# A change to a kernel

A Trainium2 kernel in raw Bass. Each change is traced through the code before it is run; then its result is given, and at the end why.

## The inputs

From the reference program:

~~~python
kernel_name = 'mk_flamingo_gated_d4_seqx_r4_9e7516'
~~~

The reference program's inputs, by name, type and shape:

~~~text
x: float32 [8, 112, 1024]
ctx_4096: float32 [8, 375, 1024]
g_xattn: float32 [4]
g_ffn: float32 [4]
L0_xattn_Wq: float32 [1536, 1024]
L0_xattn_Wk: float32 [384, 1024]
L0_xattn_Wv: float32 [384, 1024]
L0_xattn_Wo: float32 [1024, 1536]
L0_ffn_qweight: int8 [1024, 1024]
L0_ffn_wparams: float32 [1024]
L0_ffn_bias: float32 [1024]
L1_xattn_Wq: float32 [1024, 1024]
L1_xattn_bq: float32 [1024]
L1_xattn_Wk: float32 [1024, 1024]
L1_xattn_bk: float32 [1024]
L1_ffn_Wq: float32 [64, 1024]
L1_ffn_Wr: float32 [48, 64]
L1_ffn_aux_keys: float32 [256, 64]
L1_ffn_aux_values: float32 [256, 1024]
L1_ffn_Wvd: float32 [64, 1024]
L1_ffn_Wvu: float32 [1024, 64]
L1_ffn_Wu1: float32 [256, 1024]
L1_ffn_bu1: float32 [256]
L1_ffn_Wu2: float32 [1, 256]
L1_ffn_bu2: float32 [1]
L1_ffn_gate_w1: float32 []
L1_ffn_gate_bias: float32 []
L1_ffn_log_rel: float32 [256]
L2_xattn_Wq: float32 [1024, 1024]
L2_xattn_Wk: float32 [1024, 256]
L2_xattn_Wv: float32 [1024, 256]
L2_xattn_Wo: float32 [1024, 1024]
L2_ffn_w_gate_up: float32 [8192, 1024]
L2_ffn_w_down: float32 [1024, 4096]
L3_xattn_affine_w: float32 [16]
L3_xattn_affine_b: float32 [1]
L3_ffn_gate_w: float32 [8, 1024]
L3_ffn_lora_A: float32 [8, 64, 1024]
L3_ffn_lora_B: float32 [8, 1024, 64]
~~~

## The kernel

This version passes the check below. Parts that the changes do not touch are left out, as marked.

~~~python
from contextlib import ExitStack
import concourse.bass as bass
from concourse import mybir
F32 = mybir.dt.float32
BF16 = mybir.dt.bfloat16
FP8 = mybir.dt.float8e4
I8 = mybir.dt.int8
U32 = mybir.dt.uint32
ALU = mybir.AluOpType
ACT = mybir.ActivationFunctionType
AX = mybir.AxisListType.X
B, Q, D = 8, 112, 1024
CTX = 375
P = 128
KC = D // P
PAIRS = B // 2
# ... lines 17 to 21 left out
class Banks:
    def __init__(self, nc, ctx):
        self.tile = [ctx.enter_context(nc.psum_tensor(f"bank{k}", [P, 512], F32)) for k in range(8)]
        self.full = [ctx.enter_context(nc.semaphore(f"bank_full{k}")) for k in range(8)]
        self.free = [ctx.enter_context(nc.semaphore(f"bank_free{k}")) for k in range(8)]
        self.used = [0] * 8
class Turns:
    def __init__(self, banks, order, rounds):
        self.banks, self.at, self.per = banks, {}, [0] * 8
        for name, k in order:
            self.at[name] = (k, self.per[k])
            self.per[k] += 1
        self.start = list(banks.used)
        for k in range(8):
            banks.used[k] += rounds * self.per[k]
    def tile(self, name):
        return self.banks.tile[self.at[name][0]]
    def full(self, name):
        return self.banks.full[self.at[name][0]]
    def free(self, name):
        return self.banks.free[self.at[name][0]]
    def count(self, name, turn):
        k, n = self.at[name]
        return turn * self.per[k] + (self.start[k] + n + 1)
class Scope:
    def __init__(self, nc, ctx, stage):
        self.nc, self.ctx, self.stage = nc, ctx, stage
        self.sems = []
        ctx.callback(self.clear)
    def sb(self, name, shape, dt=F32):
        return self.ctx.enter_context(self.nc.sbuf_tensor(f"{self.stage}_{name}", shape, dt))
    def sem(self, name):
        self.sems.append(self.nc.alloc_semaphore(f"{self.stage}_{name}"))
        return self.sems[-1]
# ... lines 56 to 59 left out
class Consts:
    def __init__(self, nc, ctx):
        s = Scope(nc, ctx, "const")
        self.ident = s.sb("ident", [P, P])
        self.identb = s.sb("identb", [P, P], BF16)
        self.gates = s.sb("gates", [P, 8])
def rows(v, n):
    return v.rearrange("(a d) -> a d", a=1).broadcast_to([n, v.shape[0]])
def fold(w):
    return w.rearrange("(k p) n -> p k n", p=P)
def setup(nc, C, banks, g_xattn, g_ffn, masks):
    with ExitStack() as ctx:
# ... lines 72 to 88 left out
        def _(pe):
            for k in range(8):
                pe.sem_inc(banks.free[k], 1)
def stream_x(sp, x, x_in, x_out, x_loaded, x_done, x_stored):
    for s in range(2):
        sp.dma_start(x[:, s, :], x_in[s]).then_inc(x_loaded[s], 16)
    def store(b, p, s):
        sp.wait_ge(x_done, b + 1)
        sp.dma_start(x_out[b], x[:, s, :]).then_inc(x_stored[s], 16)
        sp.wait_ge(x_stored[s], p * 16 + 16)
    with sp.Fori(0, PAIRS - 1) as p:
        for s in range(2):
            store(p * 2 + s, p, s)
            sp.dma_start(x[:, s, :], x_in[p * 2 + (s + 2)]).then_inc(x_loaded[s], 16)
    for s in range(2):
        store(B - 2 + s, PAIRS - 1, s)
class Norm:
    def __init__(self, s, n):
        self.stats = s.sb("ln_stats", [Q, n, 2, 6])
        self.mv = s.sb("ln_mv", [Q, n, 2])
        self.std = s.sb("ln_std", [Q, n, 1])
        self.rstd = s.sb("ln_rstd", [Q, n, 1])
        self.var_ready = s.sem("var_ready")
        self.std_ready = s.sem("std_ready")
# ... lines 113 to 121 left out
        act.activation(self.std[:, i, :], self.std[:, i, :], ACT.Sqrt).then_inc(self.std_ready, 1)
    def scale(self, dve, x, z, i, b):
        dve.wait_ge(self.std_ready, b + 1)
# ... lines 125 to 130 stand in the diff
    dve.scalar_tensor_tensor(out=out, in0=rest, scalar=-(n + 1.0), in1=out, op0=ALU.mult, op1=ALU.add)
    dve.drain()
# ... lines 133 to 136 left out
def quantised_ffn(nc, C, banks, gate, x_in, x_out, qweightT, wparams, bias):
    QMAX = 127.0
    with ExitStack() as ctx:
        s_ = Scope(nc, ctx, "qffn")
# ... lines 141 to 143 left out
        bi = s_.sb("bias", [Q, D])
# ... lines 145 to 160 left out
        turns = Turns(banks, [(("T", s), s) for s in range(2)]
# ... lines 162 to 164 left out
        def _(sp):
            sp.dma_start(w8[:].bitcast(U32), fold(qweightT)).then_inc(w_loaded, 16)
            sp.dma_start(wp[:], rows(wparams, Q)).then_inc(rows_loaded, 16)
            sp.dma_start(bi[:], rows(bias, Q)).then_inc(rows_loaded, 16)
            stream_x(sp, x, x_in, x_out, x_loaded, x_done, x_stored)
        @block.vector
        def _(dve):
            dve.wait_ge(w_loaded, 16)
            dve.tensor_copy(w[:, 0:KC // 2, :], w8[:, 0:KC // 2, :]).then_inc(w_cast, 1)
            with dve.Fori(0, PAIRS) as p:
# ... lines 175 to 188 left out
                for s in range(2):
                    dve.drain()
                    dve.tensor_scalar(q[:, s, :], z[:, s, :], MAGIC, QMAX, ALU.subtract, ALU.min).then_inc(q_ready, 1)
# ... lines 192 to 233 left out
        def _(pool):
            pool.wait_ge(rows_loaded, 32)
            gp = C.gates[0:Q, gate:gate + 1]
# ... lines 237 to 246 left out
def turn_rows(pe, C, turns, src, name, s, p, n=2):
# ... lines 248 to 261 left out
def project(pe, turns, lhsT, w, name, s, p, n=2):
    for h in range(n):
        t = (name, s, h)
        pe.wait_ge(turns.free(t), turns.count(t, p))
        for k in range(w.shape[1]):
# ... lines 267 to 273 stand in the diff
        wq, wk = s_.sb("wq", [P, KC, D]), s_.sb("wk", [P, KC, D])
        bq, bk = s_.sb("bq", [Q, D]), s_.sb("bk", [P, KC])
        x, z = s_.sb("x", [Q, 2, D]), s_.sb("z", [Q, 2, D])
        zT, qT, tT = (s_.sb(n, [P, 2, KC, Q]) for n in ("zT", "qT", "tT"))
        q, t_ = s_.sb("q", [Q, 2, D]), z
        cT, cN = s_.sb("ctxT", [P, 2, KC, CTX]), s_.sb("ctx", [CT, 2, CTILES, D])
# ... lines 280 to 285 stand in the diff
        x_stored = [s_.sem(f"x_stored{i}") for i in range(2)]
        ctx_loaded = [s_.sem(f"ctx_loaded{i}") for i in range(2)]
# ... lines 288 to 296 left out
        turns = Turns(banks, order, PAIRS)
        block = ctx.enter_context(nc.Block())
        @block.sync
        def _(sp):
            sp.dma_start(wq[:], fold(A["L1_xattn_WqT"])).then_inc(wq_loaded, 16)
            sp.dma_start(wk[:], fold(A["L1_xattn_Wk"])).then_inc(wk_loaded, 16)
            stream_x(sp, x, x_in, x_out, x_loaded, x_done, x_stored)
        @block.gpsimd
        def _(pool):
            pool.dma_start(bq[:], rows(A["L1_xattn_bq"], Q)).then_inc(b_loaded, 16)
# ... lines 307 to 312 stand in the diff
        @block.tensor
        def _(pe):
# ... lines 315 to 317 left out
            with pe.Fori(0, PAIRS) as p:
# ... lines 319 to 333 left out
                for s in range(2):
                    t = ("S", s, 0)
                    pe.wait_ge(tT_ready, p * 2 + (s + 1))
                    pe.wait_ge(ctx_loaded[s], p * 32 + 32)
# ... lines 338 to 361 left out
        def _(act):
            with act.Fori(0, PAIRS) as p:
                for s in range(2):
# ... lines 365 to 372 stand in the diff
                    t = ("S", s, 0)
                    act.wait_ge(max_ready, p * 2 + (s + 1))
                    act.activation(pr[:, s, :], turns.tile(t)[0:Q, 0:CTX], ACT.Exp, bias=nmax[:, s, :], scale=SCALE,
# ... lines 376 to 385 stand in the diff
                    dve.wait_ge(x_loaded[s], p * 16 + 16)
                    norm.statistics(dve, x[:, s, :], s)
# ... lines 388 to 393 stand in the diff
                        dve.wait_ge(turns.full(t), turns.count(t, p))
# ... lines 395 to 400 stand in the diff
                        dve.tensor_copy(t_[:, s, h * 512:(h + 1) * 512], turns.tile(t)[0:Q, :]).then_inc(turns.free(t), 1)
                    dve.drain().then_inc(t_ready, 1)
                for s in range(2):
# ... lines 404 to 408 left out
                    dve.tensor_tensor(total[:, s, :], nmax[:, s, :], qbk[:, s, :], ALU.subtract)
                    dve.drain()
                    dve.tensor_scalar(nmax[:, s, :], total[:, s, :], qbk[:, s, :], SCALE, ALU.add, ALU.mult).then_inc(max_ready, 1)
                for s in range(2):
# ... lines 413 to 419 left out
                    dve.tensor_scalar(coef[:, s, :], coef[:, s, :], C.gates[0:Q, gate:gate + 1], None, ALU.mult)
# ... lines 421 to 430 left out
def memory_ffn(nc, C, banks, gate, x_in, x_out, A):
    BOT, RDIM, NSLOT, HU = 64, 48, 256, 256
    TAU_LOW, TAU_HIGH, EARLY_EXIT = 0.5, 2.0, 0.05
    with ExitStack() as ctx:
        s_ = Scope(nc, ctx, "mem")
# ... lines 436 to 463 left out
        prep = Turns(banks, [("lsum", 0), ("rk", 1), ("av", 2)], 1)
        turns = Turns(banks, [(("zT", s, h), 2 * s + h) for s in range(2) for h in range(2)]
# ... lines 466 to 475 left out
        def _(sp):
            with sp.Fori(0, PAIRS) as p:
                for s in range(2):
                    sp.wait_ge(pre_free[s], p + 1)
                    sp.dma_start(x[:, s, :], x_in[p * 2 + s]).then_inc(pre_loaded[s], 16)
            for s in range(2):
                sp.wait_ge(pre_free[s], PAIRS + 1)
            stream_x(sp, x, x_in, x_out, x_loaded, x_done, x_stored)
# ... lines 484 to 554 left out
        def _(act):
# ... lines 556 to 561 left out
            with act.Fori(0, PAIRS) as p:
                act.wait_ge(pre_var, p + 1)
                act.activation(log_var[:], var_z[:], ACT.Ln, bias=1.0).then_inc(pre_log, 1)
            with act.Fori(0, PAIRS) as p:
# ... lines 566 to 573 left out
                for c in range(2):
                    act.activation(hidT[:, c, :], turns.tile("hid")[:, c * 2 * Q:(c + 1) * 2 * Q], ACT.Gelu_apprx_tanh,
                                   bias=bu1[:, c:c + 1])
# ... lines 577 to 581 left out
                for s in range(2):
                    act.wait_ge(max_ready, p * 2 + (s + 1))
                    act.activation(w[:, s, :], attn[:, s, :], ACT.Exp, bias=nmax[:, s:s + 1], accum_out=rsum[:, s:s + 1])
                    act.drain().then_inc(w_ready, 1)
                act.activation(log_var[:], var_z[:], ACT.Ln, bias=1.0)
                act.wait_ge(turns.full("learned"), turns.count("learned", p))
                act.activation(learned[:], turns.tile("learned")[0:Q, 0:2], ACT.Sigmoid, bias=bu2[:]).then_inc(turns.free("learned"), 1)
                act.drain().then_inc(sig_ready, 1)
                act.wait_ge(un_ready, p + 1)
                act.activation(coef[:], unsure[:], ACT.Sigmoid, bias=gbias[:], scale=gw1[:]).then_inc(gate_ready, 1)
# ... lines 592 to 595 left out
        def _(dve):
            for s in range(2):
                dve.sem_inc(pre_free[s], 1)
# ... lines 599 to 617 left out
            dve.sem_inc(lsum_ready, 1)
            dve.wait_ge(prep.full("lsum"), prep.count("lsum", 0))
            dve.tensor_scalar(rmean[:], prep.tile("lsum")[0:Q, 0:1], 1.0 / (B * Q), 1e-6, ALU.mult, ALU.add)\
# ... lines 621 to 624 left out
            gc = C.gates[0:Q, gate:gate + 1]
            with dve.Fori(0, PAIRS) as p:
# ... lines 627 to 636 left out
                for s in range(2):
# ... lines 638 to 646 left out
                    dve.match_replace(left[:, s, :], best[:, s, :], route[:, s, :], -3e38)
# ... lines 648 to 667 left out
                dve.tensor_scalar(unsure[:], unsure[:], TAU_LOW, 1.0 / (TAU_HIGH - TAU_LOW), ALU.subtract, ALU.mult)
# ... lines 669 to 686 left out
def experts_ffn(nc, C, banks, gate, x_in, x_out, A):
    NE, RANK = 8, 64
    R = NE * RANK
    with ExitStack() as ctx:
        s_ = Scope(nc, ctx, "moe")
# ... lines 692 to 695 left out
        place, placef = s_.sb("place", [Q, 2, 8], U32), s_.sb("placef", [Q, 2, 8])
# ... lines 697 to 705 left out
        turns = Turns(banks, [(("zT", s, i), 4 * s + i) for s in range(2) for i in range(2)]
                      + [((n, s), 4 * s + i) for n, i in (("gate", 2), ("h", 3)) for s in range(2)]
# ... lines 708 to 712 left out
        def _(sp):
            stream_x(sp, x, x_in, x_out, x_loaded, x_done, x_stored)
# ... lines 715 to 721 left out
        def _(pe):
            pe.wait_ge(w_loaded, 16 * len(weights))
            with pe.Fori(0, PAIRS) as p:
# ... lines 725 to 727 left out
                for s in range(2):
                    pe.wait_ge(zT_ready, p * 2 + (s + 1))
                    for name, w, n in (("gate", gT, NE), ("h", aT, R)):
# ... lines 731 to 742 left out
        def _(act):
            with act.Fori(0, PAIRS) as p:
# ... lines 745 to 748 left out
                for s in range(2):
                    t = ("gate", s)
                    act.wait_ge(max_ready, p * 2 + (s + 1))
                    act.activation(prob[:, s, :], turns.tile(t)[0:Q, 0:NE], ACT.Exp, bias=nmax[:, s:s + 1]).then_inc(turns.free(t), 1)
# ... lines 753 to 756 left out
        def _(dve):
            dve.wait_ge(numbered, 1)
            gc = C.gates[0:Q, gate:gate + 1]
            with dve.Fori(0, PAIRS) as p:
# ... lines 761 to 765 left out
                for s in range(2):
                    t = ("gate", s)
                    dve.wait_ge(turns.full(t), turns.count(t, p))
                    dve.tensor_reduce(nmax[:, s:s + 1], turns.tile(t)[0:Q, 0:NE], AX, ALU.max, negate=True).then_inc(max_ready, 1)
                for s in range(2):
# ... lines 771 to 779 left out
                    dve.max_index(place[:, s, :], best[:, s, :], prob[:, s, :])
# ... lines 781 to 794 left out
                    dve.tensor_tensor(h[:, s, :].rearrange("q (e r) -> q e r", e=NE),
                                      turns.tile(t)[0:Q, :].rearrange("q (e r) -> q e r", e=NE),
                                      w8[:, s, :].unsqueeze(2).broadcast_to([Q, NE, RANK]), ALU.mult).then_inc(turns.free(t), 1)
# ... lines 798 to 805 left out
def latent_attention(nc, C, banks, gate, x_in, x_out, A, nearest):
# ... lines 807 to 813 left out
    with ExitStack() as ctx:
        s_ = Scope(nc, ctx, "latent")
# ... lines 816 to 820 left out
        q, qT = s_.sb("q", [Q, DQ]), s_.sb("qT", [HD, H, Q])
        pr, pT = s_.sb("probs", [Q, 2, S]), s_.sb("probsT", [P, 2, 4, Q])
# ... lines 823 to 838 stand in the diff
            s_.sem(n) for n in ("max_ready", "probs_ready", "pT_ready", "heads_done", "o_ready", "oT_ready", "y_ready", "x_done"))
        groups = ([("v", i) for i in range(CTILES)] + [("zT", 0, i) for i in range(2)] + [("v", 3)]
# ... lines 841 to 850 left out
        turns = Turns(banks, order, B)
        block = ctx.enter_context(nc.Block())
        @block.sync
        def _(sp):
            def load_x(b, s):
                sp.dma_start(x[:, s, :], x_in[b]).then_inc(x_loaded[s], 16)
# ... lines 857 to 866 stand in the diff
                    load_x(p * 2 + s, s)
# ... lines 868 to 879 stand in the diff
            pool.dma_start(wo[:], fold(A["L0_xattn_WoT"])).then_inc(wo_loaded, 16)
            with pool.Fori(0, PAIRS) as p:
# ... lines 882 to 885 left out
        def _(pe):
# ... lines 887 to 892 left out
            def sequence(b):
                pe.wait_ge(ctx_loaded, b * 16 + 16)
# ... lines 895 to 951 left out
                pe.wait_ge(wo_loaded, 16)
                for i in range(2):
# ... lines 954 to 995 stand in the diff
                              turns.tile(("qT", i))[0:HD, 0:4 * Q].rearrange("p (j q) -> p j q", j=4))
                        act.drain().then_inc(qT_ready, 1)
                    for h in range(H):
                        t = ("S", h)
                        act.wait_ge(max_ready, b * H + (h + 1))
                        if h >= 2:
                            act.wait_ge(turns.full(("pT", h - 2)), turns.count(("pT", h - 2), b))
# ... lines 1003 to 1011 stand in the diff
                    act.drain().then_inc(oT_ready, 1)
                    for i in range(2):
                        empty(("y", i), y[:, i * 512:(i + 1) * 512], turns.tile(("y", i))[0:Q, :],
                              scale=C.gates[0:Q, gate:gate + 1])
                    act.drain().then_inc(y_ready, 1)
                    act.wait_ge(x_done, b + 1)
                    act.dma_start(x_out[b], x[:, s, :]).then_inc(x_stored[s], 16)
# ... lines 1019 to 1050 stand in the diff
                            t = ("S", h)
                            dve.wait_ge(turns.full(t), turns.count(t, b))
                            dve.tensor_reduce(nmax[:, h:h + 1], turns.tile(t)[0:Q, 0:S], AX, ALU.max, negate=True)\
# ... lines 1054 to 1068 left out
                        if h >= 0 and h % G == G - 1:
# ... lines 1070 to 1074 left out
                            dve.tensor_tensor(o[:, g * G * HD:(g + 1) * G * HD].rearrange("q (h d) -> q h d", h=G),
                                              turns.tile(t)[0:Q, 0:G * HD].rearrange("q (h d) -> q h d", h=G),
                                              rsum[:, g * G:(g + 1) * G].unsqueeze(2).broadcast_to([Q, G, HD]), ALU.mult)\
                               .then_inc(turns.free(t), 1)
                            dve.drain().then_inc(o_ready, 1)
def grouped_attention(nc, C, banks, gate, x_in, x_out, A, wall, scales, codes):
# ... lines 1081 to 1083 left out
    with ExitStack() as ctx:
        s_ = Scope(nc, ctx, "grouped")
# ... lines 1086 to 1104 left out
        ctx_loaded = [s_.sem(f"ctx_loaded{i}") for i in range(2)]
# ... lines 1106 to 1125 left out
        turns = Turns(banks, order, B)
# ... lines 1127 to 1130 left out
        def every(eng, sequence):
            with eng.Fori(0, PAIRS - 1) as p:
# ... lines 1133 to 1137 left out
        def _(sp):
            sp.dma_start(wk[:], fold(A["L2_xattn_Wk"])).then_inc(wkv_loaded, 16)
            sp.dma_start(cT[:, 0], A["ctxT"][0].rearrange("(k p) n -> p k n", p=P)).then_inc(ctx_loaded[0], 16)
            sp.dma_start(wv[:], fold(A["L2_xattn_Wv"])).then_inc(wkv_loaded, 16)
            for s in range(2):
                sp.dma_start(x[:, s, :], x_in[s]).then_inc(x_loaded[s], 16)
            sp.dma_start(wq[:], fold(A["L2_xattn_Wq"])).then_inc(wq_loaded, 16)
            sp.dma_start(cT[:, 1], A["ctxT"][1].rearrange("(k p) n -> p k n", p=P)).then_inc(ctx_loaded[1], 16)
            sp.dma_start(wo[:], fold(A["L2_xattn_Wo"])).then_inc(wo_loaded, 16)
            def sequence(p, s, last):
                for n in range(3):
                    slot, turn, u = unit(p, s, n)
                    sp.wait_ge(code_ready, p * 6 + (3 * s + n + 1))
                    sp.dma_start(codes[u], code[:, slot, :].bitcast(U32)).then_inc(code_stored[slot], 16)
                    sp.dma_start(scales[u], scale[:, slot, :]).then_inc(code_stored[slot], 16)
                more = not isinstance(p, int)
                if more:
                    sp.wait_ge(ctx_free[s], p + 1)
                    sp.dma_start(cT[:, s], A["ctxT"][p * 2 + (s + 2)].rearrange("(k p) n -> p k n", p=P)).then_inc(ctx_loaded[s], 16)
                sp.wait_ge(x_done, p * 2 + (s + 1))
                sp.dma_start(x_out[p * 2 + s], x[:, s, :]).then_inc(x_stored[s], 16)
                sp.wait_ge(x_stored[s], p * 16 + 16)
                if more:
                    sp.dma_start(x[:, s, :], x_in[p * 2 + (s + 2)]).then_inc(x_loaded[s], 16)
# ... lines 1162 to 1165 left out
        def _(pe):
# ... lines 1167 to 1181 left out
            with pe.Fori(0, PAIRS) as p:
                for s in range(2):
                    b = p * 2 + s
                    pe.wait_ge(ctx_loaded[s], p * 16 + 16)
# ... lines 1186 to 1244 left out
        def _(act):
            for i in range(2):
                act.sem_inc(code_stored[i], 32)
            norm.root(act, 0, 0)
            def sequence(p, s, last):
                b = p * 2 + s
                def coded(n, first, last):
                    slot, turn, _ = unit(p, s, n)
                    if first == 0:
                        act.wait_ge(code_stored[slot], turn * 32 + 32)
                    for i in range(first, last):
                        t = ("w", n, i)
                        act.wait_ge(turns.full(t), turns.count(t, b))
                        act.sem_inc(passed, 1)
                        o = code[:, slot, :].rearrange("p (k i c) -> p k i c", i=4, c=P)[:, :, i, :] if n < 2 else \
                            code[:, slot, i * D:(i + 1) * D].rearrange("p (k c) -> p k c", c=P)
# ... lines 1261 to 1284 left out
                act.sem_inc(ctx_free[s], 1)
# ... lines 1286 to 1301 left out
                for m in range(QUADS + 2):
                    if m < QUADS:
                        for j in range(4):
# ... lines 1305 to 1309 left out
                            act.activation(pr[:, m % 3, j, :], turns.tile(t)[0:Q, 0:CTX], ACT.Exp, bias=nmax[:, m, j:j + 1],
# ... lines 1311 to 1321 left out
        def _(pool):
            for i in range(2):
                pool.dma_start(raw[:, i], wall[i]).then_inc(raw_loaded[i], 16)
            def sequence(p, s, last):
                b = p * 2 + s
                for n in range(3):
# ... lines 1328 to 1330 left out
                    slot, _, u = unit(p + after // 6, after // 3 % 2, after % 3)
                    pool.wait_ge(raw_free, p * 6 + (3 * s + n + 1))
                    pool.dma_start(raw[:, slot], wall[u]).then_inc(raw_loaded[slot], 16)
                for m in range(QUADS):
                    pool.wait_ge(sum_ready, b * QUADS + (m + 1))
                    pool.sem_inc(passed, 1)
# ... lines 1337 to 1341 left out
        def _(dve):
            def rounding(p, s, n):
                slot, turn, _ = unit(p, s, n)
                m = 4 if n < 2 else 1
                sc, rs = scale[:, slot, 0:m], rscale[:, slot, 0:m]
                dve.wait_ge(raw_loaded[slot], turn * 16 + 16)
                dve.wait_ge(code_stored[slot], turn * 32 + 32)
                dve.tensor_reduce(sc, raw[:, slot, :].rearrange("p (r w) -> p r w", r=m), AX, ALU.max, apply_absolute_value=True)
# ... lines 1350 to 1355 left out
                for i in range(4):
                    v = raw[:, slot, i * D:(i + 1) * D]
                    dve.tensor_scalar(v, v, rscale[:, slot, i % m:i % m + 1], MAGIC, ALU.mult, ALU.add)
                dve.drain()
                for i in range(4):
# ... lines 1361 to 1363 left out
                    op = dve.tensor_scalar(rounded[:, i % 2, :], raw[:, slot, i * D:(i + 1) * D], MAGIC, 7.0, ALU.subtract, ALU.min)
# ... lines 1365 to 1373 left out
            def sequence(p, s, last):
# ... lines 1375 to 1402 left out
                for i in range(2):
# ... lines 1404 to 1406 left out
                    dve.scalar_tensor_tensor(out=x[:, s, c], in0=turns.tile(t)[0:Q, :], scalar=C.gates[0:Q, gate:gate + 1],
# ... lines 1408 to 1410 left out
def hadamard_ffn(nc, C, banks, gate, x_in, x_out, A, scales, codes):
# ... lines 1412 to 1414 left out
    with ExitStack() as ctx:
        s_ = Scope(nc, ctx, "ffn")
# ... lines 1417 to 1450 left out
        def _(sp):
# ... lines 1452 to 1457 left out
            sp.dma_start(wd[:].bitcast(U32), codes[16:24].rearrange("u p w -> p u w")).then_inc(w_loaded, 16)
            stream_x(sp, x, x_in, x_out, x_loaded, x_done, x_stored)
        @block.tensor
        def _(pe):
# ... lines 1462 to 1469 left out
            with pe.Fori(0, PAIRS) as p:
# ... lines 1471 to 1484 left out
                for j in range(16):
                    for name, u0 in (("g", 0), ("u", 8)):
                        t = (name, j)
                        pe.wait_ge(turns.free(t), turns.count(t, p))
                        pe.sem_inc(passed, 1)
# ... lines 1490 to 1505 left out
                for s in range(2):
# ... lines 1507 to 1515 left out
                    for i in range(2):
                        t = ("y", s, i)
                        pe.wait_ge(turns.free(t), turns.count(t, p))
                        pe.sem_inc(passed, 1)
# ... lines 1520 to 1524 left out
        def _(act):
            for i in range(2):
                t = ("sd", i)
                act.wait_ge(prep.full(t), prep.count(t, 0))
                act.activation(sdb[:, i * 512:(i + 1) * 512], prep.tile(t)[0:Q, :], ACT.Copy,
                               scale=C.gates[0:Q, gate:gate + 1]).then_inc(prep.free(t), 1)
# ... lines 1531 to 1576 left out
        def _(dve):
            dve.wait_ge(w_loaded, 16 * 8)
            dve.wait_ge(sdb_ready, 1)
            def integers(dst, src, m, scale, rscale, unit):
# ... lines 1581 to 1592 left out
                return dve.tensor_scalar(dst, src, MAGIC, 7.0, ALU.subtract, ALU.min)
            with dve.Fori(0, PAIRS) as p:
# ... lines 1595 to 1603 left out
                both = sxb[:].unsqueeze(1).broadcast_to([P, 2, N2])
# ... lines 1605 to 1620 left out
                for s in range(2):
                    for i in range(8):
# ... lines 1623 to 1630 left out
                        dve.tensor_tensor(o[:, :, 1], a[:, :, 0], t1, ALU.subtract).then_inc(turns.free(t), 1)
                    dve.drain().then_inc(sum_ready, 1)
                    for k in range(1, 5):
                        src, dst = (ha, hb) if k % 2 else (hb, ha)
                        (a, b), (c, d) = half(src[:], k), half(dst[:], k)
                        if k > 1:
                            dve.drain()
                            dve.wait_ge(diff_ready, (p * 2 + s) * 4 + (k - 1))
                            dve.sem_inc(sum_ready, 1)
                        sa, sb, sc = (v[:].rearrange("q (m two c) -> q m two c", two=2, c=P << k) for v in (src, src, dst))
                        dve.tensor_tensor(sc[:, :, 0], sa[:, :, 0], sb[:, :, 1], ALU.add)
                        for l in range(1 << k):
                            dve.tensor_tensor(d[:, :, l, SPLIT:P], a[:, :, l, SPLIT:P], b[:, :, l, SPLIT:P], ALU.subtract)
# ... lines 1644 to 1659 left out
def gather_points(nc, C, banks, gate, x_in, x_out, A, nearest):
    K, R, AR = 16, Q // 16, KC * Q // 16
    U = 2 * K
    with ExitStack() as ctx:
        s_ = Scope(nc, ctx, "points")
# ... lines 1665 to 1667 left out
        bias, count, eights = s_.sb("bias", [P, 1]), s_.sb("count", [P, 1]), s_.sb("eights", [P, KC])
        idx = s_.sb("idx", [P, 2, KC, K], U32)
# ... lines 1670 to 1690 left out
        for u in range(U + 2):
# ... lines 1692 to 1697 left out
            if u >= 2 and (u - 2) % 4 == 3:
                steps.append(("turn", (u - 2) // 4))
# ... lines 1700 to 1712 left out
        turns = Turns(banks, order, PAIRS)
        block = ctx.enter_context(nc.Block())
        @block.sync
        def _(sp):
            sp.dma_start(wcol[:], A["L3_xattn_affine_w"]).then_inc(consts_loaded, 16)
            sp.dma_start(sel[:], A["row_mask"]).then_inc(consts_loaded, 16)
            sp.dma_start(bias[:], rows(A["L3_xattn_affine_b"], P)).then_inc(consts_loaded, 16)
            sp.dma_start(count[:], A["count"]).then_inc(consts_loaded, 16)
            sp.dma_start(eights[:], rows(A["eights"], P)).then_inc(consts_loaded, 16)
            for s in range(2):
                sp.dma_start(x[:, s, :], x_in[s]).then_inc(x_loaded[s], 16)
            def sequence(p, s):
# ... lines 1725 to 1731 left out
                sp.dma_start(x_out[b], x[:, s, :]).then_inc(x_stored[s], 16)
                sp.wait_ge(x_stored[s], p * 16 + 16)
            with sp.Fori(0, PAIRS - 1) as p:
                for s in range(2):
                    sequence(p, s)
                    sp.dma_start(x[:, s, :], x_in[p * 2 + (s + 2)]).then_inc(x_loaded[s], 16)
# ... lines 1738 to 1740 left out
        def _(pool):
            with pool.Fori(0, PAIRS) as p:
                for s in range(2):
                    pool.wait_ge(idx_used, p * 2 + (s + 1))
                    pool.dma_start(idx[:, s], nearest[p * 2 + s]).then_inc(idx_loaded[s], 16)
        @block.tensor
        def _(pe):
            pe.wait_ge(wsel_ready, 1)
            with pe.Fori(0, PAIRS) as p:
                for name, i in steps:
                    if name == "spread":
# ... lines 1752 to 1754 left out
                        for h in range(2):
                            t = (name, i, h)
                            pe.wait_ge(turns.free(t), turns.count(t, p))
                            for j in range(4):
                                mm = pe.matmul(turns.tile(t)[:, j * P:(j + 1) * P], lob[:, s, 4 * h + j, k:k + 1].broadcast_to([P, P]),
# ... lines 1760 to 1779 left out
                    elif name == "turn":
# ... lines 1781 to 1783 left out
                        pe.sem_inc(passed, 1)
# ... lines 1785 to 1797 left out
        def _(act):
            with act.Fori(0, PAIRS) as p:
                norm.root(act, 0, p * 2)
                for name, i in steps:
# ... lines 1802 to 1811 left out
                    elif name == "turn":
# ... lines 1813 to 1819 left out
        def _(dve):
            dve.sem_inc(idx_used, 2)
            dve.wait_ge(consts_loaded, 80)
            dve.tensor_scalar(wsel[:], sel[:], wcol[:], None, ALU.mult).then_inc(wsel_ready, 1)
            def indices(p, s):
                dve.wait_ge(idx_loaded[s], p * 16 + 16)
                dve.tensor_copy(point[:, s], idx[:, s]).then_inc(idx_used, 1)
                dve.drain()
                dve.tensor_scalar(hi[:, s], point[:, s], 63.5, 1.0 / P, ALU.subtract, ALU.mult)
                dve.drain()
                dve.tensor_scalar(hi[:, s], hi[:, s], MAGIC, MAGIC, ALU.add, ALU.subtract)
# ... lines 1831 to 1833 left out
                dve.tensor_tensor(mask[:, s].rearrange("p t k a -> p (t k) a"),
                                  hi[:, s].rearrange("p t k -> p (t k)").unsqueeze(2).broadcast_to([P, KC * K, KC]),
                                  eights[:].unsqueeze(1).broadcast_to([P, KC * K, KC]), ALU.is_equal)
            def points(p, s):
                norm.scale(dve, x[:, s, :], z[:, s, :], s, p * 2 + s).then_inc(z_ready, 1)
            def split(p, s):
                t = ("table", s)
                dve.wait_ge(turns.full(t), turns.count(t, p))
                dve.tensor_scalar(table[:, s], turns.tile(t)[:, 0:AR], bias[:], None, ALU.add).then_inc(turns.free(t), 1)
# ... lines 1843 to 1845 left out
                dve.tensor_tensor(rest[:, s], table[:, s], part[0][:, s], ALU.subtract)
# ... lines 1847 to 1849 left out
                dve.tensor_tensor(part[2][:, s], rest[:, s], part[1][:, s], ALU.subtract)
                dve.drain().then_inc(table_ready, 1)
            def keep(p, i):
                t, s, k = ("look", i), i // K, i % K
                dve.wait_ge(turns.full(t), turns.count(t, p))
                dve.tensor_tensor(kept[:, i % 2], turns.tile(t)[:, 0:KC * AR].rearrange("p (t a r) -> p t a r", t=KC, a=KC),
                                  mask[:, s, :, k, :].unsqueeze(3).broadcast_to([P, KC, KC, R]), ALU.mult).then_inc(turns.free(t), 1)
# ... lines 1857 to 1859 left out
            def update(p, s):
                for h in range(2):
# ... lines 1862 to 1864 left out
                    op = dve.scalar_tensor_tensor(out=xs, in0=turns.tile(t)[0:Q, :].rearrange("f (j q) -> f j q", j=4),
                                                  scalar=C.gates[0:Q, gate:gate + 1], in1=xs, op0=ALU.mult, op1=ALU.add)
                    op.then_inc(turns.free(t), 1)
                dve.drain().then_inc(x_done, 1)
            with dve.Fori(0, PAIRS) as p:
# ... lines 1870 to 1873 left out
                points(p, 0)
                split(p, 0)
                for i in range(U + 1):
# ... lines 1877 to 1879 left out
                    if i == 8:
                        points(p, 1)
# ... lines 1882 to 1898 left out
def layout(a):
# ... lines 1900 to 1910 left out
    out["planes"] = a["ctx_4096"][:, 0:2].reshape(B, 2 * D)
    out["points"] = a["ctx_4096"][:, 0:2].reshape(B, 2, KC, P).transpose(0, 3, 1, 2)
# ... lines 1913 to 1931 left out
def program(nc, A, x_in, x_out, only=None):
    with ExitStack() as ctx:
        banks = Banks(nc, ctx)
        C = Consts(nc, ctx)
        setup(nc, C, banks, A["g_xattn"], A["g_ffn"], A)
        def dram(name, shape, dt=F32):
            return nc.dram_tensor(name, shape, dt, kind="Internal").ap()
        stages = {
# ... lines 1940 to 1946 stand in the diff
            "knn": lambda i, o: gather_points(nc, C, banks, 3, i, o, A, idx),
            "moe": lambda i, o: experts_ffn(nc, C, banks, 7, i, o, A),
        }
        idx = dram("nearest", (B, P, KC, 16), U32)
        scales, codes = dram("scales", (24, P, 4)), dram("codes", (24, P, 1024), U32)
        if only:
            idx = A["nearest_in"] if only == "knn" else idx
            if only == "ffn":
                scales, codes = A["scales_in"], A["codes_in"]
            stages[only](x_in, x_out)
            return
        now = x_in
        for n, (name, stage) in enumerate(stages.items()):
            then = x_out if n == len(stages) - 1 else dram(f"x_after_{name}", (B, Q, D))
            stage(now, then)
            now = then
def kernel(**inputs):
# ... lines 1964 to 1968 left out
    A = {n: nc.dram_tensor(n, v.shape, mybir.dt.from_np(v.dtype), kind="ExternalInput").ap() for n, v in arrays.items()}
    out = nc.dram_tensor("x_final", (B, Q, D), F32, kind="ExternalOutput").ap()
    program(nc, A, A["x"], out)
    return run_bass_kernel_spmd(nc, [arrays], core_ids=[0]).results[0]["x_final"]
~~~

## The check

Each version is built for the chip and then run in the instruction-level simulator with its race detector on. The run must end, and the outputs must be finite and agree with the reference within bounds. A version can fail by a data race, a semaphore race, a deadlock, NaN or inf, wrong values, a read of memory that it has not written, or a refusal by the build. The simulator fills memory that was never written with NaN and refuses most reads of bytes that still belong to an earlier tile.

## Change 1, to the kernel above

~~~diff
--- before.py
+++ after.py
@@ -125,6 +125,65 @@
         dve.reciprocal(self.rstd[:, i, :], self.std[:, i, :])
         dve.drain()
         return dve.tensor_scalar(z, x, self.mv[:, i, 0:1], self.rstd[:, i, :], ALU.subtract, ALU.mult)
+class Nearest:
+    def __init__(self, s, tiles, slots, ranks, A):
+        self.tiles, self.slots, self.ranks, self.A = tiles, slots, ranks, A
+        n = len(tiles)
+        self.xy, self.here = s.sb("xy", [P, slots, 2, D]), s.sb("here", [P, slots, 2, KC])
+        self.near, self.far = s.sb("near", [P, slots, D]), s.sb("far", [P, slots, D])
+        self.top, self.rank = s.sb("top", [P, 2, 8]), s.sb("rank", [P, n, 2, 8], U32)
+        self.xy_loaded = [s.sem(f"xy_loaded{i}") for i in range(slots)]
+        self.xy_free, self.here_ready, self.sq_ready, self.sq_free, self.rank_ready, self.rank_stored = (
+            s.sem(n) for n in ("xy_free", "here_ready", "sq_ready", "sq_free", "rank_ready", "rank_stored"))
+    def credits(self, dve):
+        dve.sem_inc(self.xy_free, self.slots)
+        dve.sem_inc(self.sq_free, self.slots)
+        dve.sem_inc(self.rank_stored, 16)
+    def load(self, sp, b, slot):
+        sp.wait_ge(self.xy_free, b + 1)
+        sp.dma_start(self.xy[:, slot], self.A["planes"][b].rearrange("(a n) -> a n", a=1).broadcast_to([P, 2 * D])
+                     .rearrange("p (c n) -> p c n", c=2)).then_inc(self.xy_loaded[slot], 16)
+        sp.dma_start(self.here[:, slot], self.A["points"][b]).then_inc(self.xy_loaded[slot], 16)
+    def begin(self, dve, b, slot, turn):
+        dve.wait_ge(self.xy_loaded[slot], turn * 32 + 32)
+        dve.tensor_scalar(self.here[:, slot], self.here[:, slot], -1.0, None, ALU.mult).then_inc(self.here_ready, 1)
+    def squares(self, act, b, slot, i):
+        n, t = len(self.tiles), self.tiles[i]
+        k = (slot * n + i) % self.slots
+        if i == 0:
+            act.wait_ge(self.here_ready, b + 1)
+        act.wait_ge(self.sq_free, b * n + (i + 1))
+        act.activation(self.near[:, k], self.xy[:, slot, 0], ACT.Square, bias=self.here[:, slot, 0, t:t + 1])
+        act.activation(self.far[:, k], self.xy[:, slot, 1], ACT.Square, bias=self.here[:, slot, 1, t:t + 1])\
+           .then_inc(self.sq_ready, 1)
+    def sort(self, dve, b, slot, i):
+        n = len(self.tiles)
+        k = (slot * n + i) % self.slots
+        near, far, top = self.near[:, k], self.far[:, k], self.top
+        dve.wait_ge(self.sq_ready, b * n + (i + 1))
+        if i == 0:
+            dve.wait_ge(self.rank_stored, b * 16 + 16)
+        dve.scalar_tensor_tensor(out=near, in0=near, scalar=-1.0, in1=far, op0=ALU.mult, op1=ALU.subtract)
+        dve.drain()
+        dve.max(top[:, 0, :], near)
+        dve.drain()
+        dve.max_index(self.rank[:, i, 0, :], top[:, 0, :], near)
+        dve.match_replace(far, top[:, 0, :], near, -3e38)
+        dve.drain()
+        dve.max(top[:, 1, :], far)
+        dve.drain()
+        dve.max_index(self.rank[:, i, 1, :], top[:, 1, :], far)
+        dve.drain().then_inc(self.sq_free, 1)
+        if i == n - 1:
+            dve.sem_inc(self.xy_free, 1)
+            dve.sem_inc(self.rank_ready, 1)
+    def store(self, eng, b):
+        t0, n = self.tiles[0], len(self.tiles)
+        eng.wait_ge(self.rank_ready, b + 1)
+        eng.dma_start(self.ranks[b][:, t0:t0 + n, :].rearrange("p t k -> p (t k)"), self.rank[:].rearrange("p t a k -> p (t a k)"))\
+           .then_inc(self.rank_stored, 16)
+    def stored(self, eng):
+        eng.wait_ge(self.rank_stored, 16 * B + 16)
 def divide(dve, out, rest, n):
     dve.tensor_scalar(rest, out, 1.0 / n, None, ALU.mult)
     dve.drain()
@@ -267,7 +326,7 @@
             mm = pe.matmul(turns.tile(t)[0:Q, :], lhsT[:, k, :], w[:, k, h * 512:(h + 1) * 512],
                            start=(k == 0), stop=(k == w.shape[1] - 1))
         mm.then_inc(turns.full(t), 1)
-def plain_attention(nc, C, banks, gate, x_in, x_out, A):
+def plain_attention(nc, C, banks, gate, x_in, x_out, A, nearest):
     SCALE = float(D) ** -0.5
     with ExitStack() as ctx:
         s_ = Scope(nc, ctx, "plain")
@@ -280,6 +339,7 @@
         pr, pT = s_.sb("probs", [Q, 2, CTX]), s_.sb("probsT", [CT, 2, CTILES, Q])
         nmax, rsum, coef = (s_.sb(n, [Q, 2, 1]) for n in ("nmax", "rsum", "coef"))
         qbk, total = s_.sb("qbk", [Q, 2, 1]), s_.sb("total", [Q, 2, 1])
+        points = Nearest(s_, [4, 5, 6, 7], 2, nearest, A)
         norm = Norm(s_, 2)
         wq_loaded, wk_loaded, b_loaded = s_.sem("wq_loaded"), s_.sem("wk_loaded"), s_.sem("b_loaded")
         x_loaded = [s_.sem(f"x_loaded{i}") for i in range(2)]
@@ -307,6 +367,8 @@
             pool.dma_start(bk[:], A["L1_xattn_bk"]).then_inc(b_loaded, 16)
             with pool.Fori(0, PAIRS) as p:
                 for s in range(2):
+                    points.load(pool, p * 2 + s, s)
+                for s in range(2):
                     pool.wait_ge(ctx_free[s], p + 1)
                     pool.dma_start(cT[:, s], A["ctxT"][p * 2 + s].rearrange("(k p) n -> p k n", p=P)).then_inc(ctx_loaded[s], 16)
                     pool.dma_start(cN[:, s], A["ctx_4096"][p * 2 + s].rearrange("(t p) n -> p t n", p=CT)).then_inc(ctx_loaded[s], 16)
@@ -365,8 +427,12 @@
                     norm.root(act, s, p * 2 + s)
                 for s in range(2):
                     copy_turned(act, turns, zT[:, s], "zT", s, p, zT_ready)
+                for i in range(4):
+                    points.squares(act, p * 2, 0, i)
                 for s in range(2):
                     copy_turned(act, turns, qT[:, s], "qT", s, p, qT_ready)
+                for i in range(4):
+                    points.squares(act, p * 2 + 1, 1, i)
                 for s in range(2):
                     copy_turned(act, turns, tT[:, s], "tT", s, p, tT_ready)
                 for s in range(2):
@@ -376,10 +442,14 @@
                                    accum_out=rsum[:, s, :])
                     act.drain().then_inc(turns.free(t), 1)
                     act.drain().then_inc(probs_ready, 1)
+                for s in range(2):
+                    points.store(act, p * 2 + s)
+            points.stored(act)
         @block.vector
         def _(dve):
             for s in range(2):
                 dve.sem_inc(ctx_free[s], 1)
+            points.credits(dve)
             dve.wait_ge(b_loaded, 32)
             with dve.Fori(0, PAIRS) as p:
                 for s in range(2):
@@ -388,6 +458,10 @@
                 for s in range(2):
                     norm.scale(dve, x[:, s, :], z[:, s, :], s, p * 2 + s).then_inc(z_ready, 1)
                 for s in range(2):
+                    points.begin(dve, p * 2 + s, s, p)
+                for s in range(2):
+                    for i in range(2):
+                        points.sort(dve, p * 2, 0, 2 * s + i)
                     for h in range(2):
                         t = ("q", s, h)
                         c = slice(h * 512, (h + 1) * 512)
@@ -395,6 +469,8 @@
                         dve.tensor_tensor(q[:, s, c], turns.tile(t)[0:Q, :], bq[:, c], ALU.add).then_inc(turns.free(t), 1)
                     dve.drain().then_inc(q_ready, 1)
                 for s in range(2):
+                    for i in range(2):
+                        points.sort(dve, p * 2 + 1, 1, 2 * s + i)
                     for h in range(2):
                         t = ("t", s, h)
                         dve.wait_ge(turns.full(t), turns.count(t, p))
@@ -823,16 +899,12 @@
         o, oT = q, s_.sb("oT", [P, OC, Q])
         y = z
         nmax, rsum = s_.sb("nmax", [Q, H]), s_.sb("rsum", [Q, H])
-        xy, here = s_.sb("xy", [P, 2, D]), s_.sb("here", [P, 2, KC])
-        near, far = s_.sb("near", [P, D]), s_.sb("far", [P, D])
-        top, rank = s_.sb("top", [P, 2, 8]), s_.sb("rank", [P, KC, 2, 8], U32)
+        points = Nearest(s_, [0, 1, 2, 3], 1, nearest, A)
         norm = Norm(s_, 1)
         wk_loaded, wv_loaded, wq_loaded, wo_loaded = (s_.sem(n) for n in ("wk_loaded", "wv_loaded", "wq_loaded", "wo_loaded"))
         x_loaded = [s_.sem(f"x_loaded{i}") for i in range(2)]
         x_stored = [s_.sem(f"x_stored{i}") for i in range(2)]
-        hT_free, ctx_loaded, xy_free, xy_loaded = (s_.sem(n) for n in ("hT_free", "ctx_loaded", "xy_free", "xy_loaded"))
-        here_ready, sq_ready, sq_free, rank_ready, rank_stored = (
-            s_.sem(n) for n in ("here_ready", "sq_ready", "sq_free", "rank_ready", "rank_stored"))
+        hT_free, ctx_loaded = s_.sem("hT_free"), s_.sem("ctx_loaded")
         z_ready, zT_ready, v_ready, kT_ready, q_ready, qT_ready = (
             s_.sem(n) for n in ("z_ready", "zT_ready", "v_ready", "kT_ready", "q_ready", "qT_ready"))
         max_ready, probs_ready, pT_ready, heads_done, o_ready, oT_ready, y_ready, x_done = (
@@ -857,10 +929,7 @@
             def load_rest(b):
                 sp.wait_ge(hT_free, b + 1)
                 sp.dma_start(hT[:, :, 0:CTX], A["ctxT"][b].rearrange("(k p) n -> p k n", p=P)).then_inc(ctx_loaded, 16)
-                sp.wait_ge(xy_free, b + 1)
-                sp.dma_start(xy[:], A["planes"][b].rearrange("(a n) -> a n", a=1).broadcast_to([P, 2 * D])
-                             .rearrange("p (c n) -> p c n", c=2)).then_inc(xy_loaded, 16)
-                sp.dma_start(here[:], A["points"][b]).then_inc(xy_loaded, 16)
+                points.load(sp, b, 0)
             with sp.Fori(0, PAIRS) as p:
                 for s in range(2):
                     sp.wait_ge(x_stored[s], p * 16 + 16)
@@ -868,12 +937,11 @@
                     load_rest(p * 2 + s)
             for s in range(2):
                 sp.wait_ge(x_stored[s], 16 * PAIRS + 16)
-            sp.wait_ge(rank_stored, 16 * B + 16)
+            points.stored(sp)
         @block.gpsimd
         def _(pool):
             for s in range(2):
                 pool.sem_inc(x_stored[s], 16)
-            pool.sem_inc(rank_stored, 16)
             pool.dma_start(wv[:], fold(A["L0_xattn_WvT"])).then_inc(wv_loaded, 16)
             pool.dma_start(wk[:], fold(A["L0_xattn_WkT"])).then_inc(wk_loaded, 16)
             pool.dma_start(wq[:], fold(A["L0_xattn_WqT"])).then_inc(wq_loaded, 16)
@@ -954,42 +1022,30 @@
                     fill(("y", i), b, lambda k: oT[:, k, :], lambda k: wo[:, k, i * 512:(i + 1) * 512], Q, 512, OC)
             with pe.Fori(0, B) as b:
                 sequence(b)
-        def squares(act, t):
-            act.activation(near[:], xy[:, 0, :], ACT.Square, bias=here[:, 0, t:t + 1])
-            act.activation(far[:], xy[:, 1, :], ACT.Square, bias=here[:, 1, t:t + 1]).then_inc(sq_ready, 1)
         @block.scalar
         def _(act):
             with act.Fori(0, PAIRS) as p:
                 for s in range(2):
                     b = p * 2 + s
-                    tile = 0
-                    def distances():
-                        nonlocal tile
-                        if tile == 0:
-                            act.wait_ge(here_ready, b + 1)
-                        act.wait_ge(sq_free, b * KC + (tile + 1))
-                        squares(act, tile)
-                        tile += 1
                     def empty(t, dst, src, scale=1.0):
                         act.wait_ge(turns.full(t), turns.count(t, b))
                         act.activation(dst, src, ACT.Copy, scale=scale).then_inc(turns.free(t), 1)
                     norm.root(act, 0, b)
                     for i in range(CTILES):
                         empty(("v", i), v[0:CT, i, :], turns.tile(("v", i))[0:CT, 0:DK])
-                        if i < 2:
-                            distances()
+                        if i == 1:
+                            points.squares(act, b, 0, 0)
                     copy_turned(act, turns, hT[:, :, CTX:S], "zT", 0, b, zT_ready)
                     empty(("v", 3), v[0:Q, 3, :], turns.tile(("v", 3))[0:Q, 0:DK])
                     act.drain().then_inc(v_ready, 1)
                     for i in range(KV):
                         empty(("k", i), kT[:, i, :], turns.tile(("k", i))[0:HD, 0:S])
-                        distances()
+                        if i < 3:
+                            points.squares(act, b, 0, i + 1)
                     act.drain().then_inc(kT_ready, 1)
                     for i in range(3):
                         empty(("q", i), q[:, i * 512:(i + 1) * 512], turns.tile(("q", i))[0:Q, :], scale=SCALE)
                         act.drain().then_inc(q_ready, 1)
-                        if i < 2:
-                            distances()
                     act.sem_inc(hT_free, 1)
                     for i in range(4):
                         empty(("qT", i), qT[:, 4 * i:4 * i + 4, :],
@@ -1003,9 +1059,7 @@
                         act.activation(pr[:, h % 2, :], turns.tile(t)[0:Q, 0:S], ACT.Exp, bias=nmax[:, h:h + 1],
                                        accum_out=rsum[:, h:h + 1]).then_inc(turns.free(t), 1)
                         act.drain().then_inc(probs_ready, 1)
-                    act.wait_ge(rank_ready, b + 1)
-                    act.dma_start(nearest[b].rearrange("p t k -> p (t k)"), rank[:].rearrange("p t a k -> p (t a k)"))\
-                       .then_inc(rank_stored, 16)
+                    points.store(act, b)
                     for i in range(3):
                         empty(("oT", i), oT[:, 4 * i:4 * i + 4, :],
                               turns.tile(("oT", i))[:, 0:4 * Q].rearrange("p (j q) -> p j q", j=4))
@@ -1019,32 +1073,16 @@
         @block.vector
         def _(dve):
             dve.sem_inc(hT_free, 1)
-            dve.sem_inc(xy_free, 1)
-            dve.sem_inc(sq_free, 1)
+            points.credits(dve)
             with dve.Fori(0, PAIRS) as p:
                 for s in range(2):
                     b = p * 2 + s
                     dve.wait_ge(x_loaded[s], p * 16 + 16)
                     norm.statistics(dve, x[:, s, :], 0)
                     norm.scale(dve, x[:, s, :], z[:], 0, b).then_inc(z_ready, 1)
-                    dve.wait_ge(xy_loaded, b * 32 + 32)
-                    dve.tensor_scalar(here[:], here[:], -1.0, None, ALU.mult).then_inc(here_ready, 1)
-                    dve.wait_ge(rank_stored, b * 16 + 16)
-                    for t in range(KC):
-                        dve.wait_ge(sq_ready, b * KC + (t + 1))
-                        dve.scalar_tensor_tensor(out=near[:], in0=near[:], scalar=-1.0, in1=far[:], op0=ALU.mult, op1=ALU.subtract)
-                        dve.drain()
-                        dve.max(top[:, 0, :], near[:])
-                        dve.drain()
-                        dve.max_index(rank[:, t, 0, :], top[:, 0, :], near[:])
-                        dve.match_replace(far[:], top[:, 0, :], near[:], -3e38)
-                        dve.drain()
-                        dve.max(top[:, 1, :], far[:])
-                        dve.drain()
-                        dve.max_index(rank[:, t, 1, :], top[:, 1, :], far[:])
-                        dve.drain().then_inc(sq_free, 1)
-                    dve.sem_inc(xy_free, 1)
-                    dve.sem_inc(rank_ready, 1)
+                    points.begin(dve, b, 0, b)
+                    for i in range(4):
+                        points.sort(dve, b, 0, i)
                     for step in range(H + 3):
                         h = step
                         if h < H:
@@ -1940,7 +1978,7 @@
             "a0": lambda i, o: latent_attention(nc, C, banks, 0, i, o, A, idx),
             "qffn": lambda i, o: quantised_ffn(nc, C, banks, 4, i, o, A["L0_ffn_qweightT"], A["L0_ffn_wparams"],
                                                A["L0_ffn_bias"]),
-            "a1": lambda i, o: plain_attention(nc, C, banks, 1, i, o, A),
+            "a1": lambda i, o: plain_attention(nc, C, banks, 1, i, o, A, idx),
             "mem": lambda i, o: memory_ffn(nc, C, banks, 5, i, o, A),
             "a2": lambda i, o: grouped_attention(nc, C, banks, 2, i, o, A, A["L2_weights"], scales, codes),
             "ffn": lambda i, o: hadamard_ffn(nc, C, banks, 6, i, o, A, scales, codes),
~~~

### Trace

1. Inventory.
- Hunk 1 adds `Nearest`: `xy`, `here`, `near`, `far` with `slots` copies, `top` and `rank` with one copy each, and the semaphores `xy_loaded[slot]`, `xy_free`, `here_ready`, `sq_ready`, `sq_free`, `rank_ready`, `rank_stored`.
- Hunks 2 and 3 give `plain_attention` the argument `nearest` and `Nearest(s_, [4, 5, 6, 7], 2, nearest, A)`.
- Hunk 4 puts two `points.load` calls ahead of the context loads on the pool queue.
- Hunks 5 and 6 put `squares` between the ScalarE copies, two `store` calls at the end of each pair, and `stored` after the loop.
- Hunks 7 to 9 put `credits`, two `begin` calls and eight `sort` calls on VectorE.
- The latent hunks replace the in-line search by `Nearest(s_, [0, 1, 2, 3], 1, nearest, A)`. The 16 credit moves from pool to VectorE, and squares go from eight to four per sequence.
- The last hunk passes `idx` to `a1`.

2. Latent stage, counts. `credits` gives `xy_free` 1, `sq_free` 1, `rank_stored` 16. With n=4 and slots=1, `k` is always 0. For b=0, i=0 the square waits `sq_free >= 1` and passes; i=1 waits 2, which the drain ending sort 0 supplies. For b=3, i=2 the wait is 15, which is 1 plus 14 finished sorts, so the previous reader is done. For b=7, i=3 it is 32, which is 1 plus 31. `begin(dve, b, 0, b)` waits `xy_loaded[0] >= b*32+32`, matching two DMAs of 16 per sequence. Both of those DMAs must land for the full count, since the next load waits for `xy_free`. The counts agree.

3. Latent stage, order. Can the single `rank` block VectorE? Sort b, i=0 waits `rank_stored >= b*16+16`. At b=0 the credit of 16 meets it. At b=1 it needs 32, so store 0 is needed. ScalarE issues `points.store(act, b)` in sequence b-1, after its heads, and VectorE has passed the heads of b-1 by the time it reaches sorts of b. ScalarE is free to reach that store. The four squares of b sit in the v and k copies, before any `max_ready` wait of b, so the sorts of b also get their inputs. The removed pool credit has its replacement in `credits`, and `points.stored(sp)` waits 144 = 16 + 8*16. This stage runs through.

4. Operands. `near` and `far` are [P, 1024] F32 SBUF slices starting at partition 0, so the two SBUF inputs of `scalar_tensor_tensor` share a start quadrant. `match_replace(far, top, near)` writes `far` after the subtraction has drained. `max_index` writes `rank` in U32. `ranks[b][:, 4:8, :]` has t step 16 and k step 1, so merging to 64 elements is regular, matching `rank` [P, 4, 2, 8] = 64 elements. The two stages write disjoint t ranges of `nearest`, together covering 0 to 7 before `knn` reads them.

5. Space in the plain stage. `wq` and `wk` take 65536 bytes per partition, `bq` 4096, `bk` 32, `x` and `z` 16384, three turned tiles 21504, `q` 8192, `cT` 24000. With CT=125 and CTILES=3 (from CTX=375), `cN` takes 24576 and `pT` 2688; `pr` takes 3000. That is 170008. The new tiles add 16384 + 128 + 8192 + 8192 + 64 + 256 = 33216, giving 203224. The constants add 800, and statistics and scalars a few hundred. The Trainium skill, in "SBUF — State Buffer", leaves about 208 KiB usable, 212992 bytes. The margin is over 8 KB, so the printed tiles fit.

6. Plain stage, `xy` and `near` slots. `xy_free` starts at 2: loads b=0 and b=1 wait 1 and 2 and pass. Load b=2 waits 3, given by the end of the sorts of b=0, which owned slot 0. Load b=7 waits 8 = 2 + 6, so sequence 5, the same slot, is over. For squares, m = b*4+i waits `sq_free >= m+1`, which is 2 plus m-1 finished sorts; buffer m%2 was last read by sort m-2, so it is free. `here` in slot s is negated only after `xy_loaded[s] >= p*32+32`, and ScalarE waits `here_ready >= b+1`. No race here.

7. Plain stage, `rank`. This tile is `[P, n, 2, 8]`, with no slot dimension, although slots is 2. What does sort b=1 need? `if i == 0: dve.wait_ge(self.rank_stored, b * 16 + 16)` with b=1 needs 32. `credits` gives 16. The rest must come from `store` of b=0: `.then_inc(self.rank_stored, 16)`, on the ScalarE queue. The question is where that DMA stands.

8. ScalarE's order in pair p=0: roots, zT copies, squares of b=0, qT copies, squares of b=1, tT copies, then for each s `act.wait_ge(max_ready, p * 2 + (s + 1))` with the exponential, and only then `for s in range(2): points.store(act, p * 2 + s)`. Store 0 therefore stands behind the tT copies and `max_ready >= 2`.

9. VectorE's order in pair p=0: statistics, scale, both begins. At s=0, sorts b=0 i=0 and i=1, then the q additions; at s=1, sorts b=0 i=2 and i=3, then q again. The four sorts finish, since squares 0 to 3 of b=0 stand before the qT copies and depend only on `sq_free` and `here_ready`. `rank_ready` becomes 1. Next comes the t loop, whose s=0 begins with `points.sort(dve, 1, 1, 0)`. It first waits `sq_ready >= 5`. ScalarE gets there after the qT copies: both `q_ready` increments precede this point, so square 5 issues with `sq_free` at 6. Then VectorE waits `rank_stored >= 32` while the value is 16.

10. Can ScalarE get past? The t copies and `dve.drain().then_inc(t_ready, 1)` come after this sort on VectorE, and so does the only printed increment of `max_ready`, `dve.tensor_scalar(nmax...).then_inc(max_ready, 1)`. ScalarE needs `max_ready` of 1 and then 2 before the store. VectorE needs the store before it can reach either increment. Both queues are in order. The cycle is VectorE on `rank_stored`, ScalarE on the tT bank or `max_ready`, back to VectorE. No other printed line increments `rank_stored`, and `plain_attention` has one `credits` call.

11. Does timing open the cycle? No: the value 32 needs the completion of a DMA not yet issued. The squares of b=1, i=2 onward also wait on `sq_free >= 7`, which needs sort b=1, i=0 to end, so ScalarE actually stops there, even earlier than the tT copies. The pool's load of b=2 waits on `xy_free >= 3`, already given by the end of sequence 0; it does not help.

12. Weighing. Slot counts, operands, space and the latent stage hold. The plain stage stops in its first pair on every schedule, since one shared `rank` must be stored between two sorts while the store is queued after work that depends on the second sort. The expected failure is a hang in `a1`, with VectorE at `rank_stored >= 32` and ScalarE at `sq_free >= 7`.

Verdict before the run: it deadlocks (chance of passing: 3 in 100).

### Result

The version deadlocked.

~~~text
DeadlockException: Deadlock detected!
simulate(): machine quiescent with 8 timeline(s) still parked — deadlock:
  Core 0: DVE waits for ACT, ACT waits for DVE.
  The program has branches, so an instruction said to be still to come may never run.
  Core 0: DVE is stuck at I-2772 (TensorScalarPtr, kernel.py:166): plain_rank_stored (Sem123) is 16 and must be >= 32. ACT I-2614 (DMACopy, kernel.py:183) would add 16, but comes 21 instructions after I-2578, where ACT is stuck; 1 more instruction would add to it.
  Core 0: ACT is stuck at I-2578 (Activation, kernel.py:156): plain_sq_free (Sem121) is 6 and must be >= 7. DVE I-2699 (Drain, just before kernel.py:166) adds 1 on each pass of its loop, and DVE is stuck in that loop at I-2772; 7 more instructions would add to it.
  Core 0: PL is stuck at I-12951 (FusedRegOps, just before kernel.py:144): plain_xy_free (Sem118) is 3 and must be >= 4. DVE I-2753 (EventSemaphore, just before kernel.py:469) adds 1 on each pass of its loop, and DVE is stuck in that loop at I-2772; 1 more instruction would add to it.
  Core 0: PE is stuck at I-2386 (RegisterAlu, just before kernel.py:312): plain_t_ready (Sem141) is 0 and must be >= 1. DVE I-2805 (Drain, just before kernel.py:166) would add 1, but comes 27 instructions after I-2772, where DVE is stuck; 1 more instruction would add to it.
  Core 0: SP is stuck at I-12944 (FusedRegOps, just before kernel.py:97): pl
~~~

## Trying a fix

Steps 7 to 11 found it: DVE's 16 against 32 on `plain_rank_stored` is sequence 1's first sort; ACT's 6 against 7 is step 11's square. Store 0 can leave ACT's queue; the pool queue can issue it before that sort, keeping one `rank` and one store in flight.

~~~diff
--- before.py
+++ after.py
@@ -373,4 +373,6 @@
                     pool.dma_start(cT[:, s], A["ctxT"][p * 2 + s].rearrange("(k p) n -> p k n", p=P)).then_inc(ctx_loaded[s], 16)
                     pool.dma_start(cN[:, s], A["ctx_4096"][p * 2 + s].rearrange("(t p) n -> p t n", p=CT)).then_inc(ctx_loaded[s], 16)
+                for s in range(2):
+                    points.store(pool, p * 2 + s)
         @block.tensor
         def _(pe):
@@ -443,6 +445,4 @@
                     act.drain().then_inc(turns.free(t), 1)
                     act.drain().then_inc(probs_ready, 1)
-                for s in range(2):
-                    points.store(act, p * 2 + s)
             points.stored(act)
         @block.vector
~~~

Store 0 now waits only for `rank_ready` 1 and the pair's loads, so `rank_stored` reaches 32 before the t copies. Each next store follows a sort that waited for the previous one, so counts stay 16 apart, ending at 144. No space is added. The risk is `ctx_free`: its later increments are left out, though they likely belong to the previous pair. A second hidden fault could also show, which keeps the chance below certainty. Chance of passing: 87 in 100.

The patched version stopped with an error in the simulator.

~~~text
RuntimeError: Attempt to update semaphore #123 plain_rank_stored in software dma but it must start at 0 and instead its value is 16
~~~

### A second try, on top of the first

The first cause stands, but its patch fell short: store 0 now gets past the deadlocked point and is issued, as a software DMA from the pool queue. Such a DMA's semaphore must be 0 at its first use, and `plain_rank_stored` is 16. No DMA has added to it yet; the 16 is `dve.sem_inc(self.rank_stored, 16)` in `credits`, harmless while ScalarE issued the stores. The repair has to drop the credit and lower both waits by 16. Sort b, i=0 then waits `b * 16`, one finished store for each earlier sequence, and `stored` waits `16 * B`, which is 128. `Nearest` serves both stages, so the latent stage shifts by the same 16. The printed `xy_loaded` and `ctx_loaded` semaphores of pool DMAs get no credit.

~~~diff
--- before.py
+++ after.py
@@ -139,5 +139,4 @@
         dve.sem_inc(self.xy_free, self.slots)
         dve.sem_inc(self.sq_free, self.slots)
-        dve.sem_inc(self.rank_stored, 16)
     def load(self, sp, b, slot):
         sp.wait_ge(self.xy_free, b + 1)
@@ -163,5 +162,5 @@
         dve.wait_ge(self.sq_ready, b * n + (i + 1))
         if i == 0:
-            dve.wait_ge(self.rank_stored, b * 16 + 16)
+            dve.wait_ge(self.rank_stored, b * 16)
         dve.scalar_tensor_tensor(out=near, in0=near, scalar=-1.0, in1=far, op0=ALU.mult, op1=ALU.subtract)
         dve.drain()
@@ -184,5 +183,5 @@
            .then_inc(self.rank_stored, 16)
     def stored(self, eng):
-        eng.wait_ge(self.rank_stored, 16 * B + 16)
+        eng.wait_ge(self.rank_stored, 16 * B)
 def divide(dve, out, rest, n):
     dve.tensor_scalar(rest, out, 1.0 / n, None, ALU.mult)
~~~

The semaphore is 0 when store 0 is issued. Sequence 0 waits for 0 and passes; sequence 1 waits for 16, sequence 7 for 112, and the end for 128. Each store is still ordered after the wait for the previous one, so no two overlap. The new risk is small: a wait for 0, and the same shift in the latent stage. A fault later in `a1`, not yet simulated past this store, weighs more. Chance of passing: 88 in 100.

The patched version passed the check.

The run confirms that the patched version passes in the simulator; it was not run on a chip. The patch cures the fault: both stores of a pair leave ScalarE's queue, and all eight sequences keep one `rank`. It gives up an overlap, since the pool's loads for the next pair now stand behind this pair's second store. The first forecast guessed at left-out lines for `ctx_free`; the run fits that guess. The second try calls the credit harmless while ScalarE issued the stores. That is shown only for the simulator, where the latent stage's ScalarE stores pass with such a credit; the skill's rule, given below, is for a DMA's semaphore in general.

## Why change 1 failed

Each engine runs its queue in order, so a wait can never be met when its increment is queued behind work that depends on that wait. This comes from the code. A chip would hang too (not run there); the Trainium skill's hang-debugging page lists unsatisfiable semaphore waits as a cause of hangs. Before the change only the latent stage searched, one sequence at a time, and its store stood ahead of anything that needed the next sequence's sorts.

The first try met a second rule: the semaphore of a DMA issued from the pool queue must be 0 when that DMA first uses it. The simulator enforces it, and the Trainium skill's DMA page gives the same rule for a DMA's semaphore.

The trace in hindsight. The forecast was right, and for the real cause. Steps 7 to 9 decided it, and step 11 named the exact stop. Step 10 is false where it says "ScalarE on the tT bank or `max_ready`": ScalarE stops earlier, on `sq_free`, as step 11 corrects and the message confirms. Step 1 is also false where it says "Hunks 7 to 9": `points.credits(dve)` stands in hunk 6, the `begin` and `sort` calls stand in hunks 7 and 8, and hunk 9 belongs to the latent stage; nothing rests on it.

Step 3 takes it that all four latent squares are issued, which rests on `KV` being at least 3; its value is left out. Step 5 takes CT=125 and CTILES=3 from CTX; the lines that define those two are also left out. The result settles that the build accepted the space and that the first pair reached the stop. The pass of the patched version settles the rest for the simulator only.

To carry over. When a search with one shared result tile is interleaved for two sequences, check that the first sequence's store is queued, on whichever engine issues it, behind no work that needs the second sequence's first sort. Buffer credits for the inputs do not cover the shared output tile. When a store moves to the pool queue, check also that its semaphore starts at 0, without a credit.
